# A change to a kernel

A Trainium2 kernel in raw Bass. Each change is traced through the code before it is run; then its result is given, and at the end why.

## The inputs

The reference program's inputs, by name, type and shape:

~~~text
x: float32 [8, 512, 256]
ctx_1024: float32 [8, 512, 256]
mask_1x1xSxS2_bk0: bool [1, 1, 512, 512]
L0_attn_Wq_down: float32 [256, 1024]
L0_attn_Wk_down: float32 [256, 1024]
L0_attn_Wv_down: float32 [256, 1024]
L0_attn_Wq_up_c: float32 [64, 8]
L0_attn_Wq_up_e: float32 [64, 8]
L0_attn_Wk_up_c: float32 [64, 8]
L0_attn_Wk_up_e: float32 [64, 8]
L0_attn_Wv_up: float32 [64, 16]
L0_attn_Wc: float32 [256, 256]
L0_xattn_w_q: float32 [256, 256]
L0_xattn_b_q: float32 [256]
L0_xattn_w_k: float32 [256, 256]
L0_xattn_b_k: float32 [256]
L0_xattn_w_v: float32 [256, 256]
L0_xattn_b_v: float32 [256]
L0_xattn_w_o: float32 [256, 256]
L0_xattn_b_o: float32 [256]
L0_ffn_router_w: float32 [256, 8]
L0_ffn_router_b: float32 [8]
L0_ffn_w1: float32 [8, 256, 1024]
L0_ffn_b1: float32 [8, 1024]
L0_ffn_w2: float32 [8, 1024, 256]
L0_ffn_b2: float32 [8, 256]
~~~

## The kernel

This version passes the check below. Parts that the changes do not touch are left out, as marked.

~~~python
import concourse.bass as bass
from concourse import mybir
from contextlib import ExitStack
F32 = mybir.dt.float32
F32R = mybir.dt.float32r
BF16 = mybir.dt.bfloat16
I32 = mybir.dt.int32
U8 = mybir.dt.uint8
ALU = mybir.AluOpType
ACT = mybir.ActivationFunctionType
AX = mybir.AxisListType
P = 128
B, S, C = 8, 512, 256
H, DH = 16, 16
LAT = 64
TT = S // P
KT = C // P
GROUPS, GH = 4, 4
PAIRS = H // 2
TURNS = 2 * B
NG = TURNS * GROUPS
SPAN = 16 * GROUPS
# ... lines 23 to 26 left out
VW = DH + 1
VROW = H * VW + 16
BIG = float(2 ** 30)
EPS = 1e-5
E_N, DFF, CAP = 8, 1024, 512
NT = B * TT
NTOK = B * S
# ... lines 34 to 46 stand in the diff
        at.setdefault(u, []).append(step)
    for g in range(NG):
        for kt in range(TT):
            for j in range(GH):
                put(16 * (g + 1) + 4 * kt - 2, "pv", g, kt, j)
    for g in range(NG):
        for n in range(16):
            put(16 * g + n, "st", g, n // GH, n % GH)
    for g in range(NG):
        for n in range(16):
            put(16 * g + n - 16 - AHEAD, "p1", g, n)
        put(16 * g - 9, "mt", g)
        put(16 * g - 7, "shift", g)
# ... lines 60 to 63 left out
    for t in range(TURNS):
        far, near, own, after = (SPAN * (t + i) for i in (-2, -1, 0, 1))
# ... lines 66 to 80 left out
        if is_cross(t):
            put(far + (40 if t == B else 20), "split", t)
            put(far - SPAN + 46 if t > B else far + 30, "cload", t)
            put(own + 58, "bias", t)
            put(after + 33, "ln3", t)
            put(after + 45, "table", t)
            put(after + 47, "xt3", t, 0)
            put(after + 47, "xt3", t, 1)
            put(after + 55, "lg", t, 0)
            put(after + 67, "lg", t, 1)
    base = SPAN * (B - 2)
    put(base - 20, "wload", 0)
    put(base + 5, "wsplit", 0)
    put(base + 10, "wload", 1)
# ... lines 95 to 100 stand in the diff
def ordinals(steps, of):
    place = {}
    for s in steps:
        if of(s):
            place[s] = len(place)
# ... lines 106 to 112 stand in the diff
    with ctx:
        def sb(n, shape, dt):
            return ctx.enter_context(nc.sbuf_tensor(n, shape, dt))
        def sem(n):
            return ctx.enter_context(nc.semaphore(n))
# ... lines 118 to 120 left out
        vals = sb("vals", [P, 2, TT, VROW], F32)
        xin = sb("xin", [P, TT, C], F32)
        xres = sb("xres", [P, TT, C], F32)
        xn = sb("xn", [P, TT, C], F32)
# ... lines 125 to 127 left out
        half_neg = sb("half_neg", [P, TT], F32)
# ... lines 129 to 133 left out
        wv = sb("wv", [P, 2, KT, C], F32R)
        wo = sb("wo", [P, 2, KT, C], F32R)
# ... lines 136 to 138 left out
        ocomp = sb("ocomp", [P, TT, C], F32)
# ... lines 140 to 143 left out
        ct_h = sb("ct_h", [P, KT, S], F32R)
        ct_l = sb("ct_l", [P, KT, S], F32R)
        lower_t = sb("lower_t", [P, TT, S], BF16)
# ... lines 147 to 153 stand in the diff
        rope = sb("rope", [P, 2, S], F32)
        rw = sb("rw", [P, KT, E_N], F32)
        rb = sb("rb", [P, E_N], F32)
# ... lines 157 to 169 left out
        ps_p1 = ctx.enter_context(nc.psum_tensor("ps_p1", [P, 3, S], F32))
# ... lines 171 to 179 left out
        small_loaded = sem("small_loaded")
# ... lines 181 to 190 left out
        key_row = sem("key_row")
        x_loaded = sem("x_loaded")
        xres_loaded = sem("xres_loaded")
# ... lines 194 to 199 stand in the diff
        dve_chain = sem("dve_chain")
        xn_ready = sem("xn_ready")
        xn3_ready = sem("xn3_ready")
        ct_split = sem("ct_split")
        m_ready = sem("m_ready")
        m_free = sem("m_free")
        h_done = sem("h_done")
        q_pool = sem("q_pool")
# ... lines 208 to 214 left out
        pv_done = sem("pv_done")
# ... lines 216 to 221 left out
        x_v = [a.rearrange("(b t p) c -> b p t c", b=B, p=P) for a in (x_in, x1, x_out, table)]
        key_dram = nc.dram_tensor("key_mask", [1, S], F32).ap()
        def width(g, kt):
            return 0 if is_cross(g // GROUPS) else kt * P
        def keys_of(g, qt):
# ... lines 227 to 232 stand in the diff
            return w.rearrange("p (r d j) -> p r d j", r=2, d=DH)
        def head_from(bank):
            return bank.rearrange("p (j r d) -> p r d j", r=2, d=DH)
        block = ctx.enter_context(nc.Block())
        @block.sync
        def _(sp):
            def xload(t):
                if t > 0:
                    sp.wait_ge(xn_ready, t)
                if is_cross(t):
                    sp.wait_ge(stored, 16 * (t - B + 1))
                sp.dma_start(xin[:, :, :], x_v[t // B][t % B]).then_inc(x_loaded, 16)
            xload(0)
            sp.dma_start(mask_u8, dram["mask_t"].rearrange("(a p) c -> p a c", p=P)).then_inc(mask_loaded, 16)
            sp.wait_ge(up_zero, 1)
            for hh in range(2):
                sp.dma_start(up[hh * LAT:(hh + 1) * LAT, :, hh * DH:(hh + 1) * DH], dram["up"]).then_inc(up_loaded, 16)
            for i in range(2):
                sp.dma_start(down[i].rearrange("p (a c) -> p a c", a=8),
                             dram["down_t"][i].rearrange("(a p) c -> p a c", p=P)).then_inc(down_loaded[i], 16)
            sp.dma_start(late[:, :, :], dram["rope"].rearrange("a p s -> p a s")).then_inc(rope_loaded, 16)
            sp.dma_start(down[2].rearrange("p (a c) -> p a c", a=8),
                         dram["down_t"][2].rearrange("(a p) c -> p a c", p=P)).then_inc(down_loaded[2], 16)
            sp.dma_start(wc_raw.rearrange("p (a c) -> p a c", a=KT),
                         dram["wc"].rearrange("(a p) c -> p a c", p=P)).then_inc(wc_loaded, 16)
            sp.wait_ge(kst_zero, 1)
            sp.wait_ge(qst_ones, 1)
            for r in range(2):
# ... lines 261 to 267 stand in the diff
            sp.wait_ge(mask_chain, MASK_LINKS)
            sp.dma_start(key_dram, key_mask).then_inc(key_stored, 16)
            sp.wait_ge(ones_row, 32)
            for s in STEPS:
# ... lines 272 to 274 left out
                elif kind == "stack":
                    t, side, r = s[1:]
                    qk = ("qk", t, side, r)
# ... lines 278 to 284 stand in the diff
                    for term, part in enumerate(((qk_h, qk_h, qk_l), (qk_h, qk_l, qk_h))[side]):
                        rows = slice(64 * r + term, 64 * r + 64, 4)
                        sp.dma_start(dst[rows, t % 2, :, :].bitcast(F32),
# ... lines 288 to 294 stand in the diff
                                     shift[8 * r:8 * r + 8, :].bitcast(F32)).then_inc(shifted, 16)
                elif kind == "resload":
                    t = s[1]
                    if t > 0:
                        sp.wait_ge(stored, 16 * t)
                    if t > B:
                        sp.wait_ge(xn3_ready, t - B)
# ... lines 302 to 308 stand in the diff
                    sp.wait_ge(xn3_ready, t - B + 1)
                    sp.dma_start(x_v[3][t - B][:, :, 0:C], xn[:, :, :]).then_inc(rows_stored, 16)
                elif kind == "cload":
                    t = s[1]
                    if t > B:
                        sp.wait_ge(ct_split, t - B)
                    else:
                        sp.wait_ge(w_ready, 2)
                    sp.dma_start(craw[:, :, :], dram["ctx_t"][t - B].rearrange("(a p) s -> p a s", p=P)).then_inc(c_loaded, 16)
                elif kind == "wload":
                    if s[1] == 0:
                        for i, k in enumerate(("w_q", "w_k")):
                            sp.dma_start(craw[:, i, :].rearrange("p (a c) -> p a c", a=KT),
                                         dram[k].rearrange("(a p) c -> p a c", p=P)).then_inc(w_raw, 16)
                    elif s[1] == 1:
                        sp.wait_ge(w_ready, 1)
                        sp.dma_start(craw[:, 0, :].rearrange("p (a c) -> p a c", a=KT),
                                     dram["w_v"].rearrange("(a p) c -> p a c", p=P)).then_inc(w_raw, 16)
                    else:
                        sp.wait_ge(q_pool, 4 * B)
                        sp.dma_start(wo_raw.rearrange("p (a c) -> p a c", a=KT),
                                     dram["w_o"].rearrange("(a p) c -> p a c", p=P)).then_inc(w_raw, 16)
                elif kind == "key":
                    buf = s[1]
                    sp.wait_ge(st_ready, SPAN * (B - 1 + buf))
                    sp.wait_ge(key_stored, 16)
                    for r in range(2):
                        row = 64 * r + KEY_ROW
                        sp.dma_start(kst[row:row + 1, buf, :, :].bitcast(F32),
                                     key_dram.unsqueeze(1).to_broadcast([1, PAIRS, S])).then_inc(key_row, 16)
            sp.wait_ge(stored, 16 * TURNS)
            sp.wait_ge(rows_stored, 16 * B)
        @block.gpsimd
        def _(pool):
# ... lines 343 to 350 left out
            def link(ins):
                chain[0] += 1
                ins.then_inc(pool_chain, 1)
                pool.wait_ge(pool_chain, chain[0])
# ... lines 355 to 368 left out
            def split(hi, lo, src, done):
                link(nc.gpsimd.tensor_scalar(out=hi, in0=src, scalar1=1.0, scalar2=0.0, op0=ALU.mult, op1=ALU.add))
                nc.gpsimd.tensor_tensor(out=lo, in0=src, in1=hi.bitcast(F32), op=ALU.subtract).then_inc(done, 1)
            def run(steps):
                for s in steps:
                    kind = s[0]
                    if kind == "ln":
                        t = s[1]
                        pool.wait_ge(stats_ready, t + 1)
                        if t > 0:
                            pool.wait_ge(m_ready, M[("xt", t - 1, 1)] + 1)
                        if t - 4 >= B:
                            pool.wait_ge(m_ready, M[("xt3", t - 4, 1)] + 1)
                            pool.wait_ge(rows_stored, 16 * (t - 4 - B + 1))
                        layernorm(xin, 0, xn_ready)
                    elif kind == "ln3":
                        t = s[1]
                        pool.wait_ge(stats3_ready, t - B + 1)
                        ahead = min(t + 3, TURNS - 1)
                        pool.wait_ge(m_ready, M[("xt", ahead, 1)] + 1)
                        if t > B:
                            pool.wait_ge(m_ready, M[("xt3", t - 1, 1)] + 1)
                            pool.wait_ge(rows_stored, 16 * (t - B))
# ... lines 392 to 398 stand in the diff
                        if not is_cross(t):
# ... lines 400 to 405 stand in the diff
                        pool.wait_ge(exp_done, 16 * g + 4 * kt + 4)
                        own = probs[:, kt, :, 0:P]
                        nc.gpsimd.affine_select(out=own, in_=own, compare_op=ALU.is_ge, fill=0.0, base=0,
                                                pattern=[[0, GH], [1, P]], channel_multiplier=-1).then_inc(tri_done, 1)
                    elif kind == "split":
                        t = s[1]
                        pool.wait_ge(c_loaded, 16 * (t - B + 1))
                        if t > B:
                            pool.wait_ge(m_ready, M[("v", t - 1, 1)] + 1)
                        split(ct_h[:, :, :], ct_l[:, :, :], craw[:, :, :], ct_split)
                    elif kind == "wsplit":
                        i = s[1]
                        used = (("qk", B - 1, 1, 1), ("v", B - 1, 1), ("y", B - 1, 1))[i]
                        pool.wait_ge(w_raw, (32, 48, 64)[i])
                        pool.wait_ge(m_ready, M[used] + 1)
                        if i == 0:
                            for side in range(2):
                                link(nc.gpsimd.tensor_scalar(out=wqk[:, 0, side, :, :], in0=craw[:, side, :].rearrange("p (a c) -> p a c", a=KT),
                                                             scalar1=1.0, scalar2=0.0, op0=ALU.mult, op1=ALU.add))
                                last = nc.gpsimd.tensor_tensor(out=wqk[:, 1, side, :, :], in0=craw[:, side, :].rearrange("p (a c) -> p a c", a=KT),
                                                               in1=wqk[:, 0, side, :, :].bitcast(F32), op=ALU.subtract)
                            last.then_inc(w_ready, 1)
                        else:
                            dst = (wv, wo)[i - 1]
                            src = (craw[:, 0, :], wo_raw)[i - 1].rearrange("p (a c) -> p a c", a=KT)
# ... lines 431 to 436 stand in the diff
                        last.then_inc(res_bias, 1)
            first = STEPS.index(("ln", 0)) + 1
            run(STEPS[:first])
            nc.gpsimd.memset(vals[:, :, :, :].rearrange("p a b c -> p (a b c)"), 1.0).then_inc(pool_prep, 1)
            pool.wait_ge(rope_loaded, 16)
            pool.wait_ge(small_loaded, 80)
            run(STEPS[first:])
        @block.tensor
        def _(pe):
            def project(i, bank):
# ... lines 447 to 476 left out
            def run(steps, masked):
                for s in steps:
                    kind = s[0]
# ... lines 480 to 486 stand in the diff
                        if j == 0:
                            if is_cross(t):
                                pe.wait_ge(exp_done, 16 * g + 4 * kt + 4)
                            else:
                                pe.wait_ge(tri_done, 4 * g + kt + 1)
# ... lines 492 to 498 stand in the diff
                        if kt == TT - 1 and j == GH - 1:
                            last.then_inc(pv_done, 1)
                    elif kind == "st":
                        g, kt, j = s[1:]
                        t, i, lo = g // GROUPS, 16 * g + 4 * kt + j, width(g, kt)
# ... lines 504 to 508 left out
                        pair = g % GROUPS * 2 + j // 2
# ... lines 510 to 515 left out
                    elif kind == "p1":
# ... lines 517 to 519 left out
                        if g % GROUPS == 0 and n == 0:
                            pe.wait_ge(stacked, 16 * STACK_DMAS * (t + 1))
                            if is_cross(t):
                                pe.wait_ge(key_row, 32 * min(t - B + 1, 2))
# ... lines 524 to 528 left out
                        last = nc.tensor.matmul(ps_p1[:, i % 3, 0:keys], qst[rows, t % 2, pair, qt * P:(qt + 1) * P],
                                                kst[rows, t % 2, pair, 0:keys], start=True, stop=not (masked and is_cross(t)))
# ... lines 531 to 535 left out
                    elif kind in ("xt", "xt3"):
                        t, k = s[1:]
                        if kind == "xt":
                            pe.wait_ge(xn_ready, t + 1)
                        else:
                            pe.wait_ge(xn3_ready, t - B + 1)
                        for tt in range(TT):
# ... lines 543 to 549 stand in the diff
                                last = nc.tensor.matmul(bank[:, i * E_N:(i + 1) * E_N], xnt[:, k, at], rw[:, k, :],
# ... lines 551 to 557 stand in the diff
                            pe.wait_ge(ct_split, t - B + 1)
                        src_h, src_l = (ct_h, ct_l) if is_cross(t) and side else (xt_h, xt_l)
                        last = three(bank, lambda p, k: wqk[:, p, side, k, :], slice(r * P, (r + 1) * P),
                                     src_h, src_l, slice(0, S), False)
                    elif kind == "v":
                        t = s[1]
                        if is_cross(t):
                            pe.wait_ge(w_ready, 2)
                        src_h, src_l = (ct_h, ct_l) if is_cross(t) else (xt_h, xt_l)
                        for i in range(2):
# ... lines 568 to 573 stand in the diff
                        last = nc.tensor.transpose(bank[0:16, 0:P], mx[:, g % 2, :], ident[:, :])
                    elif kind == "og":
                        pe.wait_ge(o_raw, s[1] + 1)
                        for qt in range(TT):
# ... lines 578 to 589 stand in the diff
                            tt = 2 * s[2] + i
                            last = three(bank[:, i * C:(i + 1) * C], lambda p, k: wo[:, p, k, :], slice(0, C),
                                         ot_h, ot_l, slice(tt * P, (tt + 1) * P), True)
                    if kind in M_KINDS:
                        last.then_inc(m_ready, 1)
# ... lines 595 to 597 left out
            turn = STEPS.index(("p1", GROUPS * B, 0))
            run(STEPS[:turn], False)
            varies = pe.value_load(vary[0:1, 0:1], min_val=0, max_val=1)
            with pe.If(varies == 0):
                run(STEPS[turn:], False)
            with pe.If(varies != 0):
                for s in STEPS[turn:]:
                    run([s], s[0] in ("st", "p1") and is_cross(s[1] // GROUPS))
        @block.scalar
        def _(act):
            for i in range(2):
                act.wait_ge(prep_mm, i + 1)
                for ct in range(KT):
                    last = nc.scalar.activation(head_order(wqk[:, 0, i, ct, :]), head_from(ps_p1[:, i, ct * C:(ct + 1) * C]), ACT.Copy)
                last.then_inc(prep_hi, 1)
            act.wait_ge(prep_mm, 3)
            nc.scalar.activation(wv[:, 0, :, :], ps_st[:, 0, :].rearrange("p (a c) -> p a c", a=KT), ACT.Copy).then_inc(prep_hi, 1)
            act.wait_ge(wc_loaded, 16)
            nc.scalar.activation(wo[:, 0, :, :], wc_raw.rearrange("p (a c) -> p a c", a=KT), ACT.Copy).then_inc(prep_hi, 1)
            act.wait_ge(prep_lo, 4)
# ... lines 618 to 623 stand in the diff
                    g, kt, j = s[1:]
                    i, n = 16 * g + 4 * kt + j, S - width(g, kt)
                    act.wait_ge(st_ready, i + 1)
                    nc.scalar.activation(probs[:, kt, j, 0:n], ps_st[:, i % 2, 0:n], ACT.Exp,
                                         scale=float(DH) ** -0.5).then_inc(exp_done, 1)
                elif kind == "pv" and s[2:] == (TT - 1, GH - 1):
                    g = s[1]
                    act.wait_ge(pv_done, g + 1)
                    if g > 0:
                        act.wait_ge(m_ready, M[("og", g - 1)] + 1)
                    nc.scalar.activation(oraw[:, :], ps_o[:, :], ACT.Copy).then_inc(o_raw, 1)
                elif high_first(s):
                    bank = m_bank(s)
                    act.wait_ge(m_ready, M[s] + 1)
                    if kind == "xt":
# ... lines 639 to 644 stand in the diff
                        nc.scalar.activation(qk_h[:, side, r, :], bank, ACT.Identity, bias=bqk[:, side, r:r + 1]).then_inc(h_done, 1)
        @block.vector
        def _(dve):
            chain = [0]
            def link(ins):
                chain[0] += 1
                ins.then_inc(dve_chain, 1)
                dve.wait_ge(dve_chain, chain[0])
# ... lines 653 to 658 left out
            def run(steps):
                for s in steps:
                    kind = s[0]
                    if kind in ("ln", "ln3"):
                        t = s[1]
                        i = 0 if kind == "ln" else 1
                        src, done = ((xin, stats_ready), (xres, stats3_ready))[i]
                        if kind == "ln":
                            dve.wait_ge(x_loaded, 16 * (t + 1))
# ... lines 668 to 674 stand in the diff
                            last = nc.vector.bn_stats(stats[:, i, tt, :], src[:, tt, :])
                        link(last)
                        for tt in range(TT):
                            last = nc.vector.bn_aggr(mv[:, i, tt, :], stats[:, i, tt, :])
                        last.then_inc(done, 1)
                    elif kind == "p1":
# ... lines 681 to 685 left out
                        if n == 0 and g >= 2:
                            dve.wait_ge(m_ready, M[("mt", g - 2)] + 1)
                        bank = ps_p1[:, i % 3, 0:keys]
                        if is_cross(g // GROUPS):
                            nc.vector.tensor_reduce(mx[:, g % 2, at:at + 1], bank, AX.X, ALU.max).then_inc(max_done, 1)
                        else:
# ... lines 692 to 698 stand in the diff
                    if high_first(s):
                        dve.wait_ge(h_done, HI[s] + 1)
                    if kind in ("xt", "ot"):
                        hi, lo = (xt_h, xt_l) if kind == "xt" else (ot_h, ot_l)
                        nc.vector.tensor_tensor(out=lo[:, s[2], :], in0=bank, in1=hi[:, s[2], :].bitcast(F32),
                                                op=ALU.subtract).then_inc(m_free, 1)
                    elif kind == "qk":
                        t, side, r = s[1:]
                        if not is_cross(t):
                            if PO[s] > 0:
# ... lines 709 to 718 stand in the diff
                                                           op1=ALU.subtract).then_inc(m_free, 1)
                    elif kind == "v":
                        t = s[1]
                        if t >= 2:
                            dve.wait_ge(pv_done, GROUPS * (t - 1))
# ... lines 724 to 736 stand in the diff
                                                in1=rb[:, :].unsqueeze(1).to_broadcast([P, 2, E_N]), op=ALU.add).then_inc(m_free, 1)
                    elif kind == "mt":
                        if s[1] > 0:
                            dve.wait_ge(shifted, 32 * s[1])
                        nc.vector.tensor_scalar(out=shift[:, :], in0=bank[0:16, 0:P], scalar1=-1.0, scalar2=None,
                                                op0=ALU.mult).then_inc(m_free, 1)
                    elif kind == "og":
                        g = s[1]
                        view = bank.rearrange("p (q d) -> p q d", d=32)
                        link(nc.vector.reciprocal(rec[:, g % 2, :], view[:, :, DH]))
                        nc.vector.tensor_tensor(
                            out=ocomp[:, :, (g % GROUPS) * GH * DH:(g % GROUPS + 1) * GH * DH].rearrange("p q (j d) -> p q j d", d=DH),
                            in0=bank.rearrange("p (q j d) -> p q j d", q=TT, d=32)[:, :, :, 0:DH],
                            in1=rec[:, g % 2, :].rearrange("p (q j) -> p q j", q=TT).unsqueeze(3).to_broadcast([P, TT, GH, DH]),
                            op=ALU.mult).then_inc(m_free, 1)
                    elif kind == "y":
                        t = s[1]
                        if is_cross(t):
                            dve.wait_ge(res_bias, t - B + 1)
# ... lines 756 to 758 left out
                        nc.vector.tensor_tensor(out=res, in0=bank.rearrange("p (i c) -> p i c", i=2), in1=res,
                                                op=ALU.add).then_inc(m_free, 1)
# ... lines 761 to 796 left out
            dve.wait_ge(small_loaded, 80)
            run(STEPS[first:])
def mixture(nc, out, table, logits, dram, ident):
    ctx = ExitStack()
    with ctx:
        def sb(n, shape, dt):
            return ctx.enter_context(nc.sbuf_tensor(f"moe_{n}", shape, dt))
        def sem(n):
            return ctx.enter_context(nc.semaphore(f"moe_{n}"))
        FT = DFF // P
        CT = CAP // P
        HI, LO = 32, 16
# ... lines 809 to 830 left out
        before = sb("before", [P, P], BF16)
# ... lines 832 to 892 left out
        def _(sp):
            sp.dma_start(b1[:, :, :], dram["b1"]).then_inc(in_loaded, 16)
            sp.dma_start(b2[:, :, :], dram["b2"].partition_broadcast(P)).then_inc(in_loaded, 16)
            def weights(e):
# ... lines 897 to 900 left out
                sp.dma_start(w1r[:, q, :, :], dram["w1"][e].rearrange("(k p) f -> p k f", p=P)).then_inc(w_loaded[q], 16)
                sp.dma_start(w2r[:, q, :, :], dram["w2"][e].rearrange("(k p) f -> p k f", p=P)).then_inc(w_loaded[q], 16)
# ... lines 903 to 909 left out
            with nc.allow_non_contiguous_dma(reason="8 scores of a row"):
                sp.dma_start(table.rearrange("(t p) c -> p t c", p=P)[:, :, C:C + E_N], logits[:, :, :]).then_inc(scores_stored, 16)
# ... lines 912 to 917 left out
        def _(pool):
            n = 0
            for op in (
                lambda: nc.gpsimd.memset(ones[:, :], 1.0),
                lambda: nc.gpsimd.memset(before[:, :], 1.0),
                lambda: nc.gpsimd.affine_select(out=before[:, :], in_=before[:, :], compare_op=ALU.is_gt, fill=0.0,
                                                base=0, pattern=[[1, P]], channel_multiplier=-1),
# ... lines 925 to 934 left out
            pool.sem_inc(consts, 1)
# ... lines 936 to 945 left out
            def scatter(e):
                if e > 0:
                    pool.wait_ge(scattered, 16 * CT * e)
                for c in range(CT):
                    pool.wait_ge(weighted, CT * e + (c + 1))
                    nc.gpsimd.indirect_dma_start(out=out[:, :], out_offset=bass.IndirectOffsetOnAxis(ap=ids[:, e, c:c + 1], axis=0),
                                                 in_=part[:, e % 2, c, :], in_offset=None, compute_op=ALU.add).then_inc(scattered, 16)
# ... lines 953 to 1037 left out
        def _(act):
            act.wait_ge(exp_in, 1)
            nc.scalar.activation(logits[:, :, :], logits[:, :, :], ACT.Exp).then_inc(exp_out, 1)
            def high_w(e, part):
# ... lines 1042 to 1046 left out
                if part < 2:
                    nc.scalar.activation(w1[:, q, 0, part, :], w1r[:, q, part, :], ACT.Copy).then_inc(w_high, 1)
                else:
                    at = slice((part - 2) * FT // 2, (part - 1) * FT // 2)
                    nc.scalar.activation(w2[:, q, 0, at, :], w2r[:, q, at, :], ACT.Copy).then_inc(w_high, 1)
            def high_tokens(e, k):
                act.wait_ge(t_ready, KT * e + (k + 1))
                nc.scalar.activation(tok_h[:, e % 2, k, :], ps_a[:, k, :], ACT.Copy).then_inc(t_high, 1)
# ... lines 1055 to 1059 left out
            for e in range(E_N):
                for ft in range(FT):
# ... lines 1062 to 1065 left out
                    nc.scalar.activation(relu[:, i % 2, :], ps_h[:, i % 2, :], ACT.Relu, bias=b1[:, e, ft:ft + 1]).then_inc(relu_done, 1)
                    if i >= 4:
                        act.wait_ge(y_ready, i - 3)
                    nc.scalar.activation(hid_h[:, i % 4, :], ps_h[:, i % 2, :], ACT.Relu, bias=b1[:, e, ft:ft + 1]).then_inc(hid_high, 1)
# ... lines 1070 to 1074 left out
        def _(dve):
            n = [0]
            def link(ins):
                n[0] += 1
                ins.then_inc(dve_chain, 1)
                dve.wait_ge(dve_chain, n[0])
# ... lines 1081 to 1086 left out
            nc.vector.tensor_tensor(out=logits[:, :, :], in0=logits[:, :, :], in1=tot[:, :].unsqueeze(2).to_broadcast([P, NT, E_N]),
                                    op=ALU.mult).then_inc(scored, 1)
# ... lines 1089 to 1093 left out
            STEPS = 5
            base = n[0]
            def bit_step(k, q, chain):
# ... lines 1097 to 1104 left out
                with nc.allow_low_precision("counts up to 32 are exact"):
                    nc.vector.tensor_reduce(cnt[:, :], ge[:, :, :], AX.X, ALU.add).then_inc(cnt_ready, 1)
# ... lines 1107 to 1126 left out
            with nc.allow_low_precision("counts up to 32 are exact"):
                nc.vector.tensor_reduce(cnt[:, :], above[:, :, :], AX.X, ALU.add).then_inc(cnt_ready, 1)
# ... lines 1129 to 1140 left out
            nc.vector.tensor_tensor(out=picked[:, :, :], in0=rank_v, in1=above[:, :, :], op=ALU.add).then_inc(pre_in, 1)
# ... lines 1142 to 1147 left out
            def one_hots(e):
# ... lines 1149 to 1158 left out
                nc.vector.tensor_scalar(out=hot_id[:, q, :, 1, :], in0=hot_lo[:, q, :, :], scalar1=part_no[:, 0:1], scalar2=None,
                                        op0=ALU.mult).then_inc(hot_ready, 1)
            def take_ids(e):
# ... lines 1162 to 1164 left out
                nc.vector.scalar_tensor_tensor(out=id_tok[:, e, :], in0=ps_a[0:HI, 0, 0:LO], scalar=float(P), in1=id_part[:, q, :],
                                               op0=ALU.mult, op1=ALU.add).then_inc(id_ready, 1)
# ... lines 1167 to 1175 left out
            def low_tokens(e, k):
                dve.wait_ge(t_high, KT * e + (k + 1))
                if k == 0:
                    nc.vector.tensor_copy(own[:, e % 2, :], tok[:, e % 2, :, C + e]).then_inc(own_kept, 1)
# ... lines 1180 to 1190 left out
            for e in range(E_N):
# ... lines 1192 to 1215 left out
                for c in range(CT):
                    nc.vector.tensor_scalar(out=part[:, e % 2, c, :], in0=part[:, e % 2, c, :], scalar1=own[:, e % 2, c:c + 1],
                                            scalar2=None, op0=ALU.mult).then_inc(weighted, 1)
def layout(inputs):
    import numpy as np
    def arr(k):
        return np.asarray(inputs[k])
    def stack_order(w):
        v = w.reshape(w.shape[:-1] + (PAIRS, 2, DH))
        n = v.ndim
        return v.transpose(tuple(range(n - 3)) + (n - 2, n - 1, n - 3)).reshape(w.shape)
    out = {
        "x": arr("x").reshape(NTOK, C),
        "down_t": np.stack([arr(f"L0_attn_W{k}_down").T for k in "qkv"]),
        "wc": arr("L0_attn_Wc"),
        "up": np.stack([np.concatenate((arr("L0_attn_Wq_up_c"), arr("L0_attn_Wq_up_e")), axis=1),
                        np.concatenate((arr("L0_attn_Wk_up_c"), arr("L0_attn_Wk_up_e")), axis=1),
                        arr("L0_attn_Wv_up")], axis=1),
        "ctx_t": arr("ctx_1024").transpose(0, 2, 1),
        "mask_t": arr("mask_1x1xSxS2_bk0")[0, 0].T.copy(),
# ... lines 1236 to 1242 stand in the diff
    dim = DH // 2
    inv = (1.0 / 10000.0 ** (np.arange(0, dim, 2, dtype=np.float32) / np.float32(dim))).astype(np.float32)
    ang = np.arange(S, dtype=np.float32)[None, :] * np.concatenate((inv, inv))[:, None]
    sign = np.where(np.arange(dim) % 2 == 0, -1.0, 1.0).astype(np.float32)[:, None]
    cos = np.concatenate((np.ones((dim, S), np.float32), np.cos(ang).astype(np.float32)))
    sin = np.concatenate((np.zeros((dim, S), np.float32), np.sin(ang).astype(np.float32) * sign))
    out["rope"] = np.repeat(np.stack((cos, sin)), PAIRS, axis=1)
    return {k: np.ascontiguousarray(v) for k, v in out.items()}
def decoder_layer(nc, dram, out):
# ... lines 1252 to 1270 left out
def kernel(**inputs):
# ... lines 1272 to 1275 left out
    arrays, dram = {}, {}
    for name, a in layout(inputs).items():
        arrays[f"in_{name}_dram"] = a
        dram[name] = nc.dram_tensor(f"in_{name}_dram", a.shape, mybir.dt.from_np(a.dtype), kind="ExternalInput").ap()
# ... lines 1280 to 1283 left out
~~~

## The check

Each version is built for the chip and then run in the instruction-level simulator with its race detector on. The run must end, and the outputs must be finite and agree with the reference within bounds. A version can fail by a data race, a semaphore race, a deadlock, NaN or inf, wrong values, a read of memory that it has not written, or a refusal by the build. The simulator fills memory that was never written with NaN and refuses most reads of bytes that still belong to an earlier tile.

## Change 1, to the kernel above

~~~diff
--- before.py
+++ after.py
@@ -34,13 +34,15 @@
 ROW = C + E_N
 AHEAD = 13
 ORDER = {"pv": 0, "st": 1, "p1": 2}
-M_KINDS = ("xt", "qk", "v", "mt", "og", "ot", "y", "xt3", "lg")
+M_KINDS = ("xt", "qk", "v", "mt", "og", "ot", "y", "xt3", "lg", "bo")
 def is_cross(t):
     return t >= B
 def pooled(s):
     return s[0] == "qk" and (not is_cross(s[1]) or s[2] == 0)
 def high_first(s):
-    return s[0] in ("xt", "ot") or (s[0] == "qk" and not pooled(s))
+    return s[0] in ("xt", "ot") or (s[0] == "qk" and not pooled(s)) or by_scalar(s)
+def by_scalar(s):
+    return s[0] == "xt3" or (s[0] in ("qk", "v") and is_cross(s[1]) and (s[0] == "v" or s[2] == 0))
 def program():
     at = {}
     def put(u, *step):
@@ -95,6 +97,7 @@
     put(base + 24, "wsplit", 1)
     put(base + SPAN, "wload", 2)
     put(base + 2 * SPAN + 36, "wsplit", 2)
+    put(base + 2 * SPAN + 39, "bo")
     put(base + SPAN + 1, "key", 0)
     put(base + 2 * SPAN + 1, "key", 1)
     return [s for u in sorted(at) for s in sorted(at[u], key=lambda s: ORDER.get(s[0], len(ORDER)))]
@@ -106,7 +109,9 @@
     return place
 STEPS = program()
 M = ordinals(STEPS, lambda s: s[0] in M_KINDS)
+BY_M = sorted(M, key=M.get)
 HI = ordinals(STEPS, high_first)
+FREED = ordinals(STEPS, lambda s: s[0] in M_KINDS and not by_scalar(s))
 PO = ordinals(STEPS, pooled)
 def attention(nc, x_in, x1, x_out, table, dram, ident, identb, logits):
     ctx = ExitStack()
@@ -147,7 +152,8 @@
         tri = sb("tri", [P, S], BF16)
         some_key = sb("some_key", [P, S], F32)
         bqk = sb("bqk", [P, 2, 2], F32)
-        bv = sb("bv", [P, C], F32)
+        bv = sb("bv", [P, KT], F32)
+        bv_wide = sb("bv_wide", [P, KT, P], F32)
         bo = sb("bo", [P, C], F32)
         late = sb("late", [P, 2, S], F32)
         cosb, sinb, wo_raw, xnt = late[:, 0, :], late[:, 1, :], late[:, 0, :], late
@@ -194,6 +200,7 @@
         c_loaded = sem("c_loaded")
         w_raw = sem("w_raw")
         w_ready = sem("w_ready")
+        bv_spread = sem("bv_spread")
         stats_ready = sem("stats_ready")
         stats3_ready = sem("stats3_ready")
         pool_chain = sem("pool_chain")
@@ -227,6 +234,11 @@
             return S if is_cross(g // GROUPS) else (qt + 1) * P
         def p1_tile(n):
             return n % 2, n // 2 % TT, n // 8
+        def evicted(engine, s):
+            if by_scalar(s):
+                engine.wait_ge(h_done, HI[s] + 1)
+            else:
+                engine.wait_ge(m_free, FREED[s] + 1)
         def m_bank(s):
             return ps_m[:, M[s] % 2, :]
         def head_order(w):
@@ -261,7 +273,7 @@
                 row = 64 * r + SHIFT_ROW
                 sp.dma_start(kst[row:row + 1, :, :, :].bitcast(F32), qst[row:row + 1, :, :, :].bitcast(F32)).then_inc(ones_row, 16)
             sp.dma_start(bqk[:, :, :], dram["b_qk"]).then_inc(small_loaded, 16)
-            sp.dma_start(bv[:, :], dram["b_v"].partition_broadcast(P)).then_inc(small_loaded, 16)
+            sp.dma_start(bv[:, :], dram["b_v"]).then_inc(small_loaded, 16)
             sp.dma_start(bo[:, :], dram["b_o"].partition_broadcast(P)).then_inc(small_loaded, 16)
             sp.dma_start(rw[:, :, :], dram["router_w"].rearrange("(k p) e -> p k e", p=P)).then_inc(small_loaded, 16)
             sp.dma_start(rb[:, :], dram["router_b"].partition_broadcast(P)).then_inc(small_loaded, 16)
@@ -278,7 +290,7 @@
                     if pooled(qk):
                         sp.wait_ge(q_pool, PO[qk] + 1)
                     else:
-                        sp.wait_ge(m_free, M[qk] + 1)
+                        evicted(sp, qk)
                     if t >= 2:
                         sp.wait_ge(st_ready, SPAN * (t - 1))
                     dst = (qst, kst)[side]
@@ -288,7 +300,7 @@
                                      part[:, side, r, :].bitcast(F32)).then_inc(stacked, 16)
                 elif kind == "shift":
                     g = s[1]
-                    sp.wait_ge(m_free, M[("mt", g)] + 1)
+                    evicted(sp, ("mt", g))
                     for r in range(2):
                         row = 64 * r + SHIFT_ROW
                         sp.dma_start(qst[row:row + 1, g // GROUPS % 2, g % GROUPS * 2:g % GROUPS * 2 + 2, :].bitcast(F32),
@@ -302,7 +314,7 @@
                     sp.dma_start(xres[:, :, :], x_v[t // B][t % B]).then_inc(xres_loaded, 16)
                 elif kind == "store":
                     t = s[1]
-                    sp.wait_ge(m_free, M[("y", t, 1)] + 1)
+                    evicted(sp, ("y", t, 1))
                     sp.dma_start(x_v[1 + t // B][t % B], xres[:, :, :]).then_inc(stored, 16)
                 elif kind == "table":
                     t = s[1]
@@ -392,7 +404,10 @@
                         layernorm(xres, 1, xn3_ready)
                     elif pooled(s):
                         t, side, r = s[1:]
-                        pool.wait_ge(m_free, M[s] + 1)
+                        if is_cross(t):
+                            pool.wait_ge(h_done, HI[s] + 1)
+                        else:
+                            evicted(pool, s)
                         if t > 0:
                             pool.wait_ge(stacked, 16 * STACK_DMAS * t)
                         src = rope[:, r, :]
@@ -400,6 +415,8 @@
                             src = rope[:, 0, :]
                             link(nc.gpsimd.tensor_tensor(out=rope[:, 1, :], in0=rope[:, 1, :], in1=sinb, op=ALU.mult))
                             link(nc.gpsimd.tensor_tensor(out=src, in0=src, in1=rope[:, 1, :], op=ALU.add))
+                        else:
+                            link(nc.gpsimd.tensor_tensor(out=src, in0=src, in1=some_key[:, :], op=ALU.mult))
                         split(qk_h[:, side, r, :], qk_l[:, side, r, :], src, q_pool)
                     elif kind == "tri":
                         g, kt = s[1:]
@@ -431,6 +448,7 @@
                             split(dst[:, 0, :, :], dst[:, 1, :, :], src, w_ready)
                     elif kind == "bias":
                         t = s[1]
+                        evicted(pool, ("bo",))
                         pool.wait_ge(xres_loaded, 16 * (t + 1))
                         for tt in range(TT):
                             last = nc.gpsimd.tensor_tensor(out=xres[:, tt, :], in0=xres[:, tt, :], in1=bo[:, :], op=ALU.add)
@@ -480,7 +498,7 @@
                     if kind in M_KINDS:
                         bank = m_bank(s)
                         if M[s] >= 2:
-                            pe.wait_ge(m_free, M[s] - 1)
+                            evicted(pe, BY_M[M[s] - 2])
                     if kind == "pv":
                         g, kt, j = s[1:]
                         t, lo = g // GROUPS, width(g, kt)
@@ -492,7 +510,7 @@
                             if kt == 0 and g > 0:
                                 pe.wait_ge(o_raw, g)
                             if kt == 0 and g % GROUPS == 0:
-                                pe.wait_ge(m_free, M[("v", t, 1)] + 1)
+                                evicted(pe, ("v", t, 1))
                         at = VW * (GH * (g % GROUPS) + j)
                         last = nc.tensor.matmul(ps_o[32 * j:32 * j + 32, lo:S], vals[:, t % 2, kt, at:at + 32],
                                                 probs[:, kt, j, 0:S - lo], start=(kt == 0), stop=(kt == TT - 1))
@@ -543,7 +561,7 @@
                             last = nc.tensor.transpose(bank[:, tt * P:(tt + 1) * P], xn[:, tt, k * P:(k + 1) * P], ident[:, :])
                     elif kind == "lg":
                         t, half = s[1:]
-                        pe.wait_ge(m_free, M[("xt3", t, 1)] + 1)
+                        evicted(pe, ("xt3", t, 1))
                         for i in range(2):
                             at = slice((2 * half + i) * P, (2 * half + i + 1) * P)
                             for k in range(KT):
@@ -551,7 +569,7 @@
                                                         start=(k == 0), stop=(k == KT - 1))
                     elif kind == "qk":
                         t, side, r = s[1:]
-                        pe.wait_ge(m_free, M[("xt", t, 1)] + 1)
+                        evicted(pe, ("xt", t, 1))
                         if is_cross(t):
                             pe.wait_ge(w_ready, 1)
                         if is_cross(t) and side == 1:
@@ -568,6 +586,12 @@
                             tt = 2 * s[2] + i
                             last = three(bank[:, i * C:(i + 1) * C], lambda p, k: wv[:, p, k, :], slice(0, C),
                                          src_h, src_l, slice(tt * P, (tt + 1) * P), True)
+                    elif kind == "bo":
+                        pe.wait_ge(w_raw, 64)
+                        pe.wait_ge(bv_spread, 1)
+                        for k in range(KT):
+                            last = nc.tensor.matmul(bank[:, 0:C], bv_wide[:, k, :], wo_raw[:, k * C:(k + 1) * C],
+                                                    start=(k == 0), stop=(k == KT - 1))
                     elif kind == "mt":
                         g = s[1]
                         pe.wait_ge(max_done, 16 * (g + 1))
@@ -578,12 +602,12 @@
                             last = nc.tensor.transpose(bank[:, qt * P:(qt + 1) * P], oraw[:, qt * P:(qt + 1) * P], ident[:, :])
                     elif kind == "ot":
                         t, k = s[1:]
-                        pe.wait_ge(m_free, M[("og", GROUPS * t + 3)] + 1)
+                        evicted(pe, ("og", GROUPS * t + 3))
                         for qt in range(TT):
                             last = nc.tensor.transpose(bank[:, qt * P:(qt + 1) * P], ocomp[:, qt, k * P:(k + 1) * P], ident[:, :])
                     elif kind == "y":
                         t = s[1]
-                        pe.wait_ge(m_free, M[("ot", t, 1)] + 1)
+                        evicted(pe, ("ot", t, 1))
                         if is_cross(t):
                             pe.wait_ge(w_ready, 3)
                         for i in range(2):
@@ -618,6 +642,9 @@
             act.wait_ge(mask_chain, MASK_LINKS)
             act.wait_ge(key_stored, 16)
             act.wait_ge(small_loaded, 80)
+            for k in range(KT):
+                last = nc.scalar.activation(bv_wide[:, k, :], half_neg[:, 0:1].to_broadcast([P, P]), ACT.Identity, bias=bv[:, k:k + 1], scale=0.0)
+            last.then_inc(bv_spread, 1)
             for s in STEPS:
                 kind = s[0]
                 if kind == "st":
@@ -639,6 +666,25 @@
                         nc.scalar.activation(xt_h[:, s[2], :], bank, ACT.Copy).then_inc(h_done, 1)
                     elif kind == "ot":
                         nc.scalar.activation(ot_h[:, s[2], :], bank, ACT.Copy).then_inc(h_done, 1)
+                    elif kind == "xt3":
+                        t, k = s[1:]
+                        if t > B:
+                            act.wait_ge(m_ready, M[("lg", t - 1, 1)] + 1)
+                        elif k == 0:
+                            act.wait_ge(m_ready, M[("bo",)] + 1)
+                            act.wait_ge(w_ready, 3)
+                        nc.scalar.activation(xnt[:, k, :], bank, ACT.Copy).then_inc(h_done, 1)
+                    elif kind == "v":
+                        t = s[1]
+                        act.wait_ge(pv_done, GROUPS * (t - 1))
+                        for i in range(2):
+                            out = vals[:, t % 2, 2 * s[2] + i, 0:H * VW].rearrange("p (h e) -> p h e", e=VW)[:, :, 0:DH]
+                            last = nc.scalar.activation(out, bank[:, i * C:(i + 1) * C].rearrange("p (h d) -> p h d", h=H), ACT.Copy)
+                        last.then_inc(h_done, 1)
+                    elif kind == "qk" and s[2] == 0:
+                        t, side, r = s[1:]
+                        act.wait_ge(q_pool, PO[s] - 1)
+                        nc.scalar.activation(rope[:, r, :], bank, ACT.Identity, bias=bqk[:, side, r:r + 1]).then_inc(h_done, 1)
                     else:
                         t, side, r = s[1:]
                         act.wait_ge(stacked, 16 * STACK_DMAS * t)
@@ -668,7 +714,7 @@
                             if t > 0:
                                 dve.wait_ge(xn_ready, t)
                         else:
-                            dve.wait_ge(m_free, M[("y", t, 1)] + 1)
+                            evicted(dve, ("y", t, 1))
                             if t > B:
                                 dve.wait_ge(xn3_ready, t - B)
                         for tt in range(TT):
@@ -692,7 +738,7 @@
                             nc.vector.tensor_tensor_reduce(out=bank, in0=bank, in1=tri[:, S - keys:S], scale=1.0, scalar=-3.0e38,
                                                            op0=ALU.add, op1=ALU.max,
                                                            accum_out=mx[:, g % 2, at:at + 1]).then_inc(max_done, 1)
-                    if kind not in M_KINDS:
+                    if kind not in M_KINDS or by_scalar(s):
                         continue
                     bank = m_bank(s)
                     dve.wait_ge(m_ready, M[s] + 1)
@@ -709,10 +755,6 @@
                                 dve.wait_ge(q_pool, PO[s])
                             nc.vector.tensor_tensor(out=rope[:, 0, :], in0=bank, in1=cosb, op=ALU.mult)
                             nc.vector.stream_shuffle(rope[:, 1, :], bank, [i ^ 8 for i in range(32)]).then_inc(m_free, 1)
-                        elif side == 0:
-                            dve.wait_ge(q_pool, PO[s] - 1)
-                            nc.vector.scalar_tensor_tensor(out=rope[:, r, :], in0=bank, scalar=bqk[:, side, r:r + 1],
-                                                           in1=some_key[:, :], op0=ALU.add, op1=ALU.mult).then_inc(m_free, 1)
                         else:
                             nc.vector.scalar_tensor_tensor(out=qk_l[:, side, r, :], in0=bank, scalar=bqk[:, side, r:r + 1],
                                                            in1=qk_h[:, side, r, :].bitcast(F32), op0=ALU.add,
@@ -724,13 +766,10 @@
                         for i in range(2):
                             out = vals[:, t % 2, 2 * s[2] + i, 0:H * VW].rearrange("p (h e) -> p h e", e=VW)[:, :, 0:DH]
                             src = bank[:, i * C:(i + 1) * C].rearrange("p (h d) -> p h d", h=H)
-                            if is_cross(t):
-                                last = nc.vector.tensor_tensor(out=out, in0=src, in1=bv[:, :].rearrange("p (h d) -> p h d", h=H), op=ALU.add)
-                            else:
-                                last = nc.vector.tensor_copy(out, src)
+                            last = nc.vector.tensor_copy(out, src)
                         last.then_inc(m_free, 1)
-                    elif kind == "xt3":
-                        nc.vector.tensor_copy(xnt[:, s[2], :], bank).then_inc(m_free, 1)
+                    elif kind == "bo":
+                        nc.vector.tensor_tensor(out=bo[:, :], in0=bank[:, 0:C], in1=bo[:, :], op=ALU.add).then_inc(m_free, 1)
                     elif kind == "lg":
                         at = (s[1] - B) * TT + 2 * s[2]
                         nc.vector.tensor_tensor(out=logits[:, at:at + 2, :], in0=bank[:, 0:2 * E_N].rearrange("p (t e) -> p t e", e=E_N),
@@ -1236,7 +1275,7 @@
         "w_q": stack_order(arr("L0_xattn_w_q").T), "w_k": stack_order(arr("L0_xattn_w_k").T),
         "w_v": arr("L0_xattn_w_v").T, "w_o": arr("L0_xattn_w_o").T,
         "b_qk": np.stack([stack_order(arr(f"L0_xattn_b_{k}")).reshape(2, P).T for k in "qk"], axis=1),
-        "b_v": arr("L0_xattn_b_v"), "b_o": arr("L0_xattn_b_o"),
+        "b_v": arr("L0_xattn_b_v").reshape(KT, P).T, "b_o": arr("L0_xattn_b_o"),
         "router_w": arr("L0_ffn_router_w"), "router_b": arr("L0_ffn_router_b"),
         "w1": arr("L0_ffn_w1"), "b1": arr("L0_ffn_b1").reshape(E_N, DFF // P, P).transpose(2, 0, 1), "w2": arr("L0_ffn_w2"), "b2": arr("L0_ffn_b2"),
     }
~~~

### Trace

1. Inventory in diff order:
   - `M_KINDS` gains "bo"; `by_scalar` marks xt3, cross v and cross qk side 0; `high_first` includes them.
   - One "bo" step goes at base+2*SPAN+39.
   - `BY_M` and `FREED` are added.
   - `bv` becomes [P,2] and `bv_wide` [P,2,128] is new; semaphore `bv_spread` is new; helper `evicted` is new.
   - The bv DMA loses its broadcast.
   - The m_free waits of SP, Pool, PE and DVE become `evicted`.
   - Pool multiplies cross q by `some_key`; the bias step waits for bo.
   - PE gets the bo matmul.
   - ACT fills `bv_wide` and evicts xt3, v and cross q.
   - DVE loses those and adds bank into `bo`.
   - The host lays out b_v as [128,2].

2. Counting. Is each semaphore incremented once per ordinal? On ACT every `high_first` step ends in one `h_done` increment: xt, ot, xt3, v (only `last`, after two activations), qk side 0, and the final else for cross side 1. `HI` counts exactly these in STEPS order. On DVE `if kind not in M_KINDS or by_scalar(s): continue` leaves exactly the set of `FREED`, and each branch, bo included, increments `m_free` once. The counts agree.

3. Stale absolute counts. Is any `m_free` wait still indexed by M? Printed sites were stack, shift, store, pooled, the PE bank wait, pv, lg, qk, ot, y and ln3 on DVE. All are rewritten. Omitted lines cannot be judged.

4. Bank reuse. Step M=k uses bank k%2, whose last user is k-2. The old wait was m_free >= k-1, all steps through k-2. The new one waits for `BY_M[k-2]` only. Step k-1 is in the other bank, and k-4 was waited for when k-2 was issued. For a high_first step shared with DVE (xt, ot, qk side 1), `by_scalar` is false, so the wait is for DVE, which itself waited for `h_done`. The bank is free either way.

5. Cross q path. ACT writes rope[:, r, :] after `q_pool >= PO[s]-1`. For (8,0,0), PO = 8*4 = 32, so the wait is 31, and index 31 = (7,1,1) uses both rope halves on Pool. Could ACT overwrite rope[:,0,:] under it? ACT first waits for m_ready of this step, whose matmul waited `w_ready, 1`. That comes from wsplit 0 at unit 389, which itself needs m_ready of ("qk",7,1,1). The placement of qk(7,1,1) is in omitted lines; if it precedes wsplit 0 on Pool, as its wait suggests, the linked Pool sequence through rope is ordered before w_ready. The removed DVE block had the same 31 and the same w_ready route, and the route now reaches ACT by m_ready. (8,0,1) waits 32; (9,0,0) waits 33, so index 32 has released half 0. Pool then waits h_done, multiplies in place with `link`, and splits. The result (bank+bqk)*some_key is unchanged.

6. Who orders `some_key` for Pool? Its writer is not printed. ACT waits `mask_chain` before STEPS, and Pool has waited `m_free` for 32 self qk evictions by DVE, beyond the DVE preparation. If the writer is the mask chain or the DVE preamble, Pool is ordered through either. No printed line contradicts this.

7. v on ACT. For t=8 the wait is pv_done >= 28, groups 0..27, meaning turns 0..6; buffer t%2=0 was last read by turn 6. Correct. The old DVE writes of turn 6 are ordered by PE having waited for them. pv's new `evicted(pe, ("v", t, 1))` waits h_done, and ACT writes both halves in order. Deadlock? The last pv of group 27 is at 16*28+10 = 458, near+10 for t=8. ACT owes exps and `o_raw` 27 (from pv(26,3,3) at 442) before it. v's position is omitted, but split waits m_ready v(t-1,1) at near(t-1)+20 and qk precedes v, so a place after near+10 fits. No cycle is visible, though this position carries risk.

8. xt3 and `late`. xnt covers late[:,0:2], and wo_raw is late[:,0,:]. At t=8, k=0 ACT waits m_ready of bo (matmul read complete) and w_ready 3 (Pool finished both reads of wo_raw). k=1 follows in order; its bytes, sinb, were last read by Pool earlier. wload 2 waited q_pool 32. For t>8 both k wait for lg(t-1,1). lg waits xt3(t,1) via h_done, covering k=0 too. Units: bo 551, wsplit 2 at 548, xt3(8) at 623, so ACT waits only on earlier work.

9. The bo matmul. out[m,n] = sum over k,p of bv[p,k]*wo_raw[p,k*C+n]. The host puts b_v[k*128+p] at [p,k], and wo_raw is loaded "(a p) c -> p a c", so rows match. Every m gets b_v @ w_o. Both operands are F32 in SBUF with K=128, M=128, N=256, one bank, with start/stop correct. Since `ocomp` divides by the sum from the ones column of vals, weights sum to one, and adding b_v before w_o equals adding this row to b_o. PE waits w_raw 64 (four loads of 16: 2+1+1) and bv_spread.

10. bv_wide. `activation(..., half_neg[:, 0:1].to_broadcast([P, P]), Identity, bias=bv[:,k:k+1], scale=0.0)`. The Trainium skill's ScalarE page, "Activation LUTs", gives func(scale*in+bias), so a finite input yields bv exactly, while NaN would spread. half_neg's writer is omitted; ACT sits after `mask_chain, MASK_LINKS` and `key_stored, 16`, and its name fits a finite constant. small_loaded stays at five DMAs = 80, waited before. The in-order ACT queue and inc on the last cover both k.

11. bo accumulation on DVE. bo is loaded under small_loaded 80, waited before STEPS[first:]. DVE reads one PSUM and one SBUF input, legal by the PSUM page. Pool's bias for t=8 is at 570, waits `evicted(pool, ("bo",))`, and so reads the sum. Pool's wsplit 2 at 548 precedes it, so no cycle: PE's bo needs only earlier work of Pool.

12. PE branches. `turn` is at unit 16*32-29 = 483, so bo lies in both If bodies with the same order and counts; `evicted` uses static numbers.

13. Space: bv falls from 1024 to 8 bytes per partition and bv_wide adds 1024, net +8. Growth is negligible. One more semaphore is small against the 256 on the core, of which some are reserved.

14. Weighing. No certain fault appears. The riskiest new access is ACT's write of xnt over wo_raw, closed by `act.wait_ge(m_ready, M[("bo",)] + 1)` and `act.wait_ge(w_ready, 3)`. Residual risk lies in omitted lines: v's place in STEPS, and the writers of half_neg and some_key. The forecast is a pass.

Verdict before the run: it passes the check (chance of passing: 84 in 100).

### Result

The version passed the check. It also gave the right result on a Trainium2 chip.

## Why change 1 passed

A near version failed with a semaphore race:

~~~text
SemaphoreRace: PE (I-7117) waits for semaphore $135 m_free >= 207, which can be met by DVE (I-21988) (incremented it to 207) and also by DVE (I-21991) (incremented it to 208): on hardware the wait may pass after either.
~~~

From that version to this one (the hunks that bear on the fault; 10 others are left out):

~~~diff
--- before.py
+++ after.py
@@ -110,5 +110,7 @@
 STEPS = program()
 M = ordinals(STEPS, lambda s: s[0] in M_KINDS)
+BY_M = sorted(M, key=M.get)
 HI = ordinals(STEPS, high_first)
+FREED = ordinals(STEPS, lambda s: s[0] in M_KINDS and not by_scalar(s))
 PO = ordinals(STEPS, pooled)
 def attention(nc, x_in, x1, x_out, table, dram, ident, identb, logits):
@@ -233,4 +235,9 @@
         def p1_tile(n):
             return n % 2, n // 2 % TT, n // 8
+        def evicted(engine, s):
+            if by_scalar(s):
+                engine.wait_ge(h_done, HI[s] + 1)
+            else:
+                engine.wait_ge(m_free, FREED[s] + 1)
         def m_bank(s):
             return ps_m[:, M[s] % 2, :]
@@ -492,5 +499,5 @@
                         bank = m_bank(s)
                         if M[s] >= 2:
-                            pe.wait_ge(m_free, M[s] - 1)
+                            evicted(pe, BY_M[M[s] - 2])
                     if kind == "pv":
                         g, kt, j = s[1:]
@@ -732,5 +739,5 @@
                                                            op0=ALU.add, op1=ALU.max,
                                                            accum_out=mx[:, g % 2, at:at + 1]).then_inc(max_done, 1)
-                    if kind not in M_KINDS:
+                    if kind not in M_KINDS or by_scalar(s):
                         continue
                     bank = m_bank(s)
@@ -738,7 +745,4 @@
                     if high_first(s):
                         dve.wait_ge(h_done, HI[s] + 1)
-                    if by_scalar(s):
-                        dve.sem_inc(m_free, 1)
-                        continue
                     if kind in ("xt", "ot"):
                         hi, lo = (xt_h, xt_l) if kind == "xt" else (ot_h, ot_l)
~~~

The easiest place to break was the count of freed banks once ACT took over some evictions. In this version each eviction is counted by the engine that makes it. ACT attaches `h_done` to its own activation. DVE leaves at `if kind not in M_KINDS or by_scalar(s):` and attaches `m_free` only to its own reads. PE's bank wait is `evicted(pe, BY_M[M[s] - 2])`, which selects `HI` or `FREED`.

The near version kept one total in `m_free`. For ACT's steps DVE waited for `h_done` and then ran `dve.sem_inc(m_free, 1)`. That increment sits on no engine instruction. The PSUM page of the Trainium skill says that a sequencer increment waits only for dispatch of earlier instructions, so it can fire while an earlier DVE read is still in flight.

The message fits this. PE's wait for 207 can be met by I-21988 or by I-21991. One of the two is likely the bare increment and the other an attached one of a neighbouring step; the message does not say which, nor which PE wait I-7117 is. If the bare increment lands first, PE can pass while DVE still reads the bank it will overwrite. The chip's behaviour with the near version is not run.

The deciding rule, that a wait must not be open to an increment ordered neither after the wait nor after the increments it counted, is the one the message applies.

The trace in hindsight. Steps 2 to 4 decided it. They matched `HI` to ACT's increments and `FREED` to DVE's, and showed that waiting for step k-2 alone frees the bank. They did not say that every `m_free` increment is now attached to a DVE instruction, which is what the near version lacked. Recounted: 31, 32 and 33 for `q_pool`, 28 for `pv_done`, units 389, 458, 548, 551, 570, 623 and 483, and a net 8 bytes. Steps 5 and 7 rested on the unprinted places of qk and v, steps 6 and 10 on the unprinted writers of `some_key` and `half_neg`. The result settles that those places neither deadlock nor race in this run, and that the `half_neg` input spread no NaN.

To carry over. When evictions move to another engine, check that each wait counts increments attached to the instructions of the engine that evicts, or sent behind a wait for them or an explicit drain of that engine, and that no bare `sem_inc` shares a semaphore with completion increments still in flight where a wait counts only some of the increments, unless it is ordered after that wait or after the increments it counts.
